# A change to a kernel

A Trainium2 kernel in raw Bass. Each change is traced through the code before it is run; then its result is given, and at the end why.

## The inputs

From the reference program:

~~~python
kernel_name = 'mk_gnn_resnorm_d1_gnn_r32_bd027d'
_drawn_inputs = setup_inputs
def setup_inputs(seed: int=0):
    np.random.seed(seed)
    _w = jnp.asarray
    def _rec_inputs():
        import jax
        import jax.numpy as jnp
        _gk = jax.random.key(seed)
        x = -0.000202 + 1 * jax.random.normal(jax.random.fold_in(_gk, 1), (50000, 128), jnp.float32)
        _s = jax.random.randint(jax.random.fold_in(_gk, 2), (12500,), 0, 50000, jnp.int32)
        _d = jax.random.randint(jax.random.fold_in(_gk, 3), (12500,), 0, 50000, jnp.int32)
        _loop = jnp.arange(50000, dtype=jnp.int32)
        src = jnp.concatenate([_s, _d, _loop])
        dst = jnp.concatenate([_d, _s, _loop])
        _o = jnp.argsort(dst, stable=True)
        src = src[_o]
        dst = dst[_o]
        return (x, src, dst)
    x, src, dst = _rec_inputs()
    def _L0_gnn_setup():
        import jax, jax.numpy as jnp
        import numpy as np
        NUM_LAYERS = 4
        HIDDEN = 128
        N_NODES = 50000
        N_EDGES = 25000
        def _gru_cell(inp, h, w_ih, w_hh, b_ih, b_hh):
            gi = inp @ w_ih.T + b_ih
            gh = h @ w_hh.T + b_hh
            i_r, i_z, i_n = jnp.split(gi, 3, axis=-1)
            h_r, h_z, h_n = jnp.split(gh, 3, axis=-1)
            r = jax.nn.sigmoid(i_r + h_r)
            z = jax.nn.sigmoid(i_z + h_z)
            n = jnp.tanh(i_n + r * h_n)
            return (1.0 - z) * n + z * h
        key = jax.random.key(seed)
        ks = jax.random.split(key, 8)
        s = 1.0 / np.sqrt(HIDDEN)
        node_embed = jax.random.normal(ks[0], (N_NODES, HIDDEN), dtype=jnp.float32)
        edge_index = jax.random.randint(ks[1], (2, N_EDGES), 0, N_NODES, dtype=jnp.int64)
        weight = jax.random.normal(ks[2], (NUM_LAYERS, HIDDEN, HIDDEN), dtype=jnp.float32) * s
        w_ih = jax.random.normal(ks[3], (3 * HIDDEN, HIDDEN), dtype=jnp.float32) * s
        w_hh = jax.random.normal(ks[4], (3 * HIDDEN, HIDDEN), dtype=jnp.float32) * s
        b_ih = jax.random.normal(ks[5], (3 * HIDDEN,), dtype=jnp.float32) * s
        b_hh = jax.random.normal(ks[6], (3 * HIDDEN,), dtype=jnp.float32) * s
        return {'node_embed': node_embed, 'edge_index': edge_index, 'weight': weight, 'w_ih': w_ih, 'w_hh': w_hh, 'b_ih': b_ih, 'b_hh': b_hh}
    _L0_gnn_all = _L0_gnn_setup()
    _L0_gnn_in = {k: v for k, v in _L0_gnn_all.items() if k in ('weight', 'w_ih', 'w_hh', 'b_ih', 'b_hh')}
    del _L0_gnn_all
    return {'x': x, 'src': src, 'dst': dst, 'L0_gnn_weight': _L0_gnn_in['weight'], 'L0_gnn_w_ih': _L0_gnn_in['w_ih'], 'L0_gnn_w_hh': _L0_gnn_in['w_hh'], 'L0_gnn_b_ih': _L0_gnn_in['b_ih'], 'L0_gnn_b_hh': _L0_gnn_in['b_hh']}
def setup_inputs(seed=0):
    import zlib
    import numpy as np
    out = dict(_drawn_inputs(seed))
    spreads = {}
    factors = {}
    for name, (base, spread) in spreads.items():
        noise = np.random.default_rng([zlib.crc32(name.encode()), seed]).standard_normal(out[name].shape)
        drawn = base * np.exp(spread * noise) if base else spread * noise
        out[name] = jnp.asarray(drawn.astype(out[name].dtype))
    for name, factor in factors.items():
        out[name] = (out[name] * factor).astype(out[name].dtype)
    return out
~~~

## The kernel

This version passes the check below. Parts that the changes do not touch are left out, as marked.

~~~python
from contextlib import ExitStack
import concourse.bass as bass
from concourse import mybir
F32 = mybir.dt.float32
F32R = mybir.dt.float32r
I32 = mybir.dt.int32
U8 = mybir.dt.uint8
ALU = mybir.AluOpType
ACT = mybir.ActivationFunctionType
P = 128
BANK = 512
D = 128
ROWS = 125
SIXTEENTHS = 112
RPP = 4
BLK = ROWS * RPP
CP = ROWS
COLS = RPP * CP
SP = ROWS + 1
HPITCH = COLS + 2
PARTS = (slice(0, SIXTEENTHS), slice(SIXTEENTHS, ROWS))
SPANS = ((0, 42), (42, 84), (84, SP))
TILES = len(SPANS)
WIDTHS = tuple(RPP * (min(hi, ROWS) - lo) for lo, hi in SPANS)
FROM = tuple(RPP * lo for lo, hi in SPANS)
SELW = RPP * SP
CAP = TILES * P
HALF = COLS // 2
RING = 5
UNROLL = 10
# ... lines 31 to 63 left out
def build(nc, x, src, dst, weight, w_ih, w_hh, b_ih, b_hh, out):
    N = x.shape[0]
    E = src.shape[0]
    L = weight.shape[0]
    NB = N // BLK
    GROUPS = NB // UNROLL
    TURNS = NB // RING
# ... lines 71 to 73 left out
    assert TILES * FROM[1] == SELW and NB * BLK == N and GROUPS * UNROLL == NB and EP * EC == E and NCH * CHUNK == E and NB <= P and EP <= P
    assert WIN >= FINE + max(WIDTHS) + P + 1
    edge_sum = nc.dram_tensor("edge_sum", [N, D], F32, kind="Internal").ap()
    states = [x] + [nc.dram_tensor(f"state_{l}", [N, D], F32, kind="Internal").ap() for l in range(1, L)]
    columns = [None] + [nc.dram_tensor(f"columns_{l}", [NB, P, COLS], F32, kind="Internal").ap() for l in range(1, L)]
    def rows_of(t, b):
        v = t.rearrange("(b p k) f -> b p (k f)", p=ROWS, k=RPP)
        return v[bass.ds(b, 1), :, :].rearrange("b p m -> (b p) m")
# ... lines 82 to 84 left out
    with ctx:
# ... lines 86 to 89 left out
        def sem(name):
            return ctx.enter_context(nc.semaphore(name))
        ident = sb("ident", [P, P])
# ... lines 93 to 100 left out
        wf_hi = sb("wf_hi", [P, L, 3 * D], F32R)
        wf_lo = sb("wf_lo", [P, L, 3 * D], F32R)
# ... lines 103 to 114 left out
        words = [2 * EC + 1 + TILES * (3 * WIN + 1) + 2 * TILES * NB + 7 * CAP + (2 * L + 9) * D +
                 3 * CHUNK + (3 + RPP) * D]
# ... lines 117 to 143 left out
        before = sb("before", [CHUNK, CHUNK])
# ... lines 145 to 155 left out
        zeros = early(RPP * D)[0:ROWS, :]
# ... lines 157 to 160 left out
        hT = sb("hT", [P, RING, COLS])
        h_hi = sb("h_hi", [P, RING * HPITCH], F32R)
        h_lo = sb("h_lo", [P, RING * HPITCH], F32R)
        aggT = sb("aggT", [P, COLS])
        a_hi = sb("a_hi", [P, RING, COLS], F32R)
        a_lo = sb("a_lo", [P, RING, COLS], F32R)
        rg = sb("rg", [P, COLS])
        zg = sb("zg", [P, COLS])
        narg = sb("narg", [P, COLS])
        diff = sb("diff", [P, COLS])
        newT = sb("newT", [P, RING, COLS])
        o_rows = sb("o_rows", [ROWS, RING, RPP * D])
        x_rows = sb("x_rows", [ROWS, RING, RPP * D])
        y_rows = sb("y_rows", [ROWS, UNROLL, RPP * D])
        new_flat = newT[:, :, :].rearrange("p r n -> p (r n)")
# ... lines 176 to 181 left out
        bn = sb("bn", [ROWS, UNROLL, RPP, 6])
        mv = sb("mv", [ROWS, UNROLL, RPP, 4])
        veps = sb("veps", [ROWS, UNROLL, RPP])
        rstd = sb("rstd", [ROWS, UNROLL, RPP])
        nmr = sb("nmr", [ROWS, UNROLL, RPP])
        mhalf = sb("mhalf", [ROWS, RING, RPP])
        pH = ps("pH", BANK)
        pA = ps("pA", 2 * BANK)
        pR = ps("pR", BANK)
# ... lines 191 to 193 left out
        pO = ps("pO", BANK)
        def spaced(bank):
            return bank[:, 0:RPP * SP].rearrange("p (k r) -> p k r", k=RPP)
        sums_of = spaced(pA)[:, :, 0:ROWS]
        sel_at = [RPP * sum(hi - lo for lo, hi in SPANS[:j]) for j in range(TILES + 1)]
        def bank_of_rows(l, u):
            return (pO, pH)[u % 2 if l == L - 1 else 0]
        def n_bank(u):
            return (pIN[:, 0:COLS], pA[:, BANK:BANK + COLS])[u % 2]
        def part_of(parts, u):
            at = u % RING * HPITCH
            return parts[:, at:at + COLS]
        def spread(parts, u):
            whole = parts[:, :]
            return bass.AP(whole.tensor, u % RING * HPITCH, [whole.ap[0], [ROWS, RPP], [1, SP]])
        def by_rows(cols):
            return cols.rearrange("p (k r) -> p k r", k=RPP)
        def of_rows(cols, j):
            return by_rows(cols)[:, :, SPANS[j][0]:min(SPANS[j][1], ROWS)]
        def sums_of_tile(bank, j):
            return spaced(bank)[:, :, SPANS[j][0]:SPANS[j][1]]
        def sums_of_rows(bank, j):
            return spaced(bank)[:, :, SPANS[j][0]:min(SPANS[j][1], ROWS)]
        def first_bank(j):
            return (pA, pA[:, BANK:2 * BANK], pIN)[j]
        def selection(u, j):
            return sel[:, u % 2, sel_at[j]:sel_at[j + 1]].rearrange("p (k r) -> p k r", k=RPP)
# ... lines 221 to 242 left out
        s_store = [sem(f"rows_stored_{u}") for u in range(RING)]
# ... lines 244 to 246 left out
        s_hhi = sem("h_high_parts")
# ... lines 248 to 251 left out
        s_ahi = sem("agg_high_parts")
# ... lines 253 to 261 left out
        s_R = sem("r_product")
        s_Z = sem("z_product")
        s_HN = sem("hn_product")
        s_IN = sem("in_product")
        s_r = sem("r_gate")
        s_z = sem("z_gate")
        s_n = sem("n_gate")
        s_t1 = sem("r_times_hn")
        s_t2 = sem("n_argument")
        s_d = sem("h_minus_n")
        s_e = sem("z_times_difference")
        s_new = sem("new_state")
        s_pO = sem("state_transposed_back")
        s_o = sem("rows_ready")
        s_y = sem("residual_added")
        s_bn = sem("row_stats")
        s_mv = sem("row_moments")
        s_eps = sem("variance_plus_eps")
# ... lines 280 to 285 stand in the diff
        s_flag = sem("checks_added_up")
        s_count = sem("valid_edges_counted")
        s_sum0 = sem("edge_sum_cleared")
        s_eld = [sem(f"edge_rows_loaded_{l}") for l in range(L)]
        s_ego = [sem(f"edge_rows_gathered_{l}") for l in range(L)]
        s_ediag = sem("destinations_on_diagonal")
        s_ebc = sem("destinations_broadcast")
        s_esum = sem("edge_row_summed")
        s_ev = sem("edge_row_vector_steps")
        s_esc = sem("edge_row_scattered")
        s_agld = sem("edge_sums_loaded")
        block = ctx.enter_context(nc.Block())
        def blocks(eng, step):
            for u in range(UNROLL):
                step(0, u, u == 0, False)
            with eng.Fori(1, GROUPS - 1) as i:
                for u in range(UNROLL):
                    step(i, u, False, False)
            for u in range(UNROLL):
                step(GROUPS - 1, u, False, u == UNROLL - 1)
        def after(i, u, k=1):
            i, u = i + (u + k) // UNROLL, (u + k) % UNROLL
            return UNROLL * i + u, u, i
        def on_from(l, i, u, k):
# ... lines 310 to 312 left out
            if l < L - 1:
                return l + 1, (u + k) % UNROLL, (u + k) % UNROLL, 0
# ... lines 315 to 323 left out
        def landed(l, u, t):
            return s_gath[u % RING], 16 * TILES * (TURNS * l + t + 1 if u % RING else (TURNS - 1) * l + t)
# ... lines 326 to 329 left out
        def turn(i, u):
            return UNROLL // RING * i + u // RING
        def half_done(i, u, at):
# ... lines 333 to 335 left out
            hi, hu = i + first // UNROLL, first % UNROLL
            if isinstance(hi, int) and hi < 0:
                return None
            return slice(hu, hu + RING), turn(hi, hu)
        def exists(i, u, k):
            return not isinstance(i, int) or UNROLL * i + u + k < NB
        def exists_before(i, u, k):
            return not isinstance(i, int) or UNROLL * i + u >= k
# ... lines 344 to 348 left out
        def _(sp):
# ... lines 350 to 359 left out
            def load_x(b, u):
                for part in PARTS:
                    sp.dma_start(x_rows[part, u % RING, :], rows_of(x, b)[part, :]).then_inc(s_xld[u % RING], 16)
            for u in range(RING):
                load_x(u, u)
            def indices(b, u):
                sp.dma_start(idx[:, u % RING, :],
                             edge_src[:, bass.ds(b, 1), :].rearrange("p o j -> p (o j)")).then_inc(s_idx[u % RING], 16)
            def load_columns(l, b, u):
                sp.dma_start(hT[:, u % RING, :], columns_of(columns[l], b)).then_inc(s_load[u % RING], 16)
            def store_columns(l, b, u):
                sp.wait_ge(s_new, l * NB + b + 1)
                sp.nop(nofuse=True)
                sp.dma_start(columns_of(columns[l + 1], b), newT[:, u % RING, :]).then_inc(s_cstore[u % RING], 16)
            def store(l, b, u, in_place=False):
                sp.wait_ge(s_o, l * NB + b + 1)
                sp.nop(nofuse=True)
                to = out if l == L - 1 else states[l + 1]
# ... lines 378 to 383 stand in the diff
                        sp.wait_ge(s_pH, NB)
                        for u in range(RING):
                            load_x(u, u)
                    for j in range(TILES):
                        sp.wait_ge(s_gath0[j], 16 * (l + 1))
                    sp.wait_ge(*landed(l, 1, 0))
                    sp.nop(nofuse=True)
                    for c in range(RING, RING + 2):
                        indices(c, c)
                    def step(i, u, first, last):
                        b = UNROLL * i + u
                        if exists(i, u, RING + 2) or (l < L - 1 and exists(i, u, 2)):
                            cb, cu, ci = after(i, u, 2)
                            if unsplit(l, cb):
                                sp.wait_ge(*landed(l, cu, turn(ci, cu)))
# ... lines 399 to 402 left out
                        if l < L - 1:
                            if exists_before(i, u, 2):
                                store(l, *after(i, u, -2)[:2])
                            if exists_before(i, u, 1):
                                store_columns(l, *after(i, u, -1)[:2])
                        elif exists_before(i, u, ROWLAG) and exists(i, u, RING - ROWLAG):
# ... lines 409 to 411 left out
                        if l == 0 and exists(i, u, RING):
                            sp.wait_ge(s_pH, b + 1)
                            sp.nop(nofuse=True)
                            load_x(b + RING, u)
                        if l and exists(i, u, RING):
                            sp.wait_ge(s_d, l * NB + b + 1)
                            sp.nop(nofuse=True)
                            load_columns(l, b + RING, u)
                        if l == L - 1 and exists_before(i, u, OUTLAG):
                            store(l, *after(i, u, -OUTLAG)[:2])
                        if l < L - 1 and not exists(i, u, RING):
                            sp.wait_ge(s_d, l * NB + b + 1)
                            sp.wait_ge(s_cstore[u % RING], 16 * (TURNS * l + 1))
                            load_columns(l + 1, u % RING, u)
                    blocks(sp, step)
# ... lines 427 to 433 stand in the diff
                                sp.wait_ge(s_olast, RING - k + 1)
                            store(l, NB - k, UNROLL - k, True)
                for u in range(RING):
                    sp.wait_ge(s_store[u], 32 * TURNS * L)
                    sp.wait_ge(s_cstore[u], 16 * TURNS * (L - 1))
            def general_path():
                sp.wait_ge(s_pH, PRE)
                for u in range(RING):
                    sp.wait_ge(s_xld[u], 32)
                for l in range(L):
                    if l:
                        sp.wait_ge(s_store[0], 32 * NB * l)
                    with sp.Fori(0, NB) as b:
                        sp.dma_start(rows_of(edge_sum, b), zeros[:, :]).then_inc(s_sum0, 16)
                    sp.wait_ge(s_sum0, 16 * NB * (l + 1))
# ... lines 449 to 459 left out
                    def one(b, first):
                        if not (first and l == 0):
                            sp.wait_ge(s_store[0], 32 * (l * NB + b))
                            sp.nop(nofuse=True)
                        sp.dma_start(x_rows[:, 0, :], rows_of(states[l], b)).then_inc(s_load[0], 16)
                        if l == L - 1:
                            for part in PARTS:
                                sp.dma_start(x_rows[part, 1, :], rows_of(x, b)[part, :]).then_inc(s_xld[0], 16)
                        sp.dma_start(y_rows[:, 1, :], rows_of(edge_sum, b)).then_inc(s_agld, 16)
                        store(l, b, 0)
                    one_by_one(sp, one)
                sp.wait_ge(s_store[0], 32 * NB * L)
# ... lines 472 to 478 left out
        def _(pool):
            nc.gpsimd.memset(dst_i[:, EC:EC + 1], N).then_inc(s_const, 1)
            nc.gpsimd.memset(ones[:, :], 1.0).then_inc(s_const, 1)
            nc.gpsimd.memset(ident[:, :], 0.0).then_inc(s_zero, 1)
            nc.gpsimd.iota(node_of_col[:, :], [[FROM[1], TILES], [1, RPP], [RPP, SP // TILES]], base=0, channel_multiplier=0,
# ... lines 484 to 491 left out
            nc.gpsimd.affine_select(out=ident[:, :], in_=ident[:, :], compare_op=ALU.not_equal, fill=1.0, base=0,
# ... lines 493 to 497 left out
            for parts in (h_hi, h_lo):
                pads = parts[:, :].bitcast(F32).rearrange("p (r c) -> p r c", c=HPITCH)[:, :, COLS:HPITCH]
# ... lines 500 to 518 left out
            for l, whole in enumerate((rg, zg, narg, diff)):
                nc.gpsimd.tensor_tensor(wf_lo[:, l, :], whole[:, 0:3 * D], wf_hi[:, l, :].bitcast(F32),
                                        ALU.subtract).then_inc(s_wlo, 1)
            last_node = pool.to_reg(N - 1)
            def split_h(l, b, u, behind=None, whole=False, ready=1):
                cols = slice(0, COLS if whole or not halved(l) else HALF)
                pool.wait_ge(s_hhi, l * NB + b + ready)
# ... lines 526 to 533 left out
            def gather(l, b, u, t, used):
                g = l * NB + b
                if used:
                    pl, pb = (l - 1, NB - RING + b) if isinstance(b, int) and b < RING else (l, b - RING)
                    if unsplit(pl, pb):
                        pool.wait_ge(s_pA, pl * NB + pb + 1)
                    else:
                        pool.wait_ge(s_glo, split_blocks(pl, pb) + 1)
                if isinstance(b, int) and b < RING and l == 0:
                    pool.wait_ge(s_v, V_IDX)
                else:
                    pool.wait_ge(s_idx[u % RING], 16 * (TURNS * l + t))
                pool.nop(nofuse=True)
                for j in range(TILES):
                    pool.indirect_dma_start(
                        out=gath[:, u % RING, j, :], out_offset=None, in_=states[l],
# ... lines 550 to 556 left out
            def fast_path():
                for l in range(L):
                    def step(i, u, first, last):
                        b = UNROLL * i + u
                        if first and l:
                            for v in range(RING):
                                pool.wait_ge(s_store[v], 32 * TURNS * l)
# ... lines 564 to 573 left out
                        if exists(i, u, RING) and not (l == L - 1 and opening(i) and u < RING + 1):
                            gather(l, b + RING, u, turn(i, u) + 1, True)
                    blocks(pool, step)
                    if l == L - 1:
                        root(slice(RING, UNROLL - LATE), TURNS - 1)
                        root(slice(UNROLL - LATE, UNROLL), TURNS)
            def general_path():
                for l in range(L):
                    def edge_row(r, first):
# ... lines 583 to 585 left out
                        for frm, at, to in ((states[l], e_src, e_rows), (edge_sum, e_dst, e_old)):
# ... lines 587 to 609 left out
        def _(pe):
# ... lines 611 to 617 left out
            for l in range(L):
                nc.tensor.transpose(pH[:, l * D:(l + 1) * D], w_in[:, l, :], ident[:, :])
            for c in range(3):
                nc.tensor.transpose(pO[:, c * D:(c + 1) * D], wih_in[:, c, :], ident[:, :])
            for c in range(3):
                last = nc.tensor.transpose(pR[:, c * D:(c + 1) * D], whh_in[:, c, :], ident[:, :])
            last.then_inc(s_wt, 1)
            pe.wait_ge(s_wtc, 3)
            for l, bank in enumerate((pZ, pHN, pIN, pH)):
                nc.tensor.matmul(bank[:, 0:3 * D], wT[:, l, :], wihT[:, :], start=True, stop=True).then_inc(s_wf, 1)
# ... lines 628 to 630 left out
            def turn_h(g, u, loaded, loads, start):
                pe.wait_ge(loaded, 16 * loads)
                at_least(s_hhi, g, start)
                for k in range(RPP):
                    last = nc.tensor.transpose(pH[:, k * CP:k * CP + ROWS], x_rows[:, u % RING, k * D:(k + 1) * D],
                                               ident[0:ROWS, 0:ROWS])
# ... lines 637 to 641 left out
            def keep_busy(count):
                for _ in range(count):
                    nc.tensor.matmul(pH[:, 0:COLS], ident_r[:, :], part_of(h_hi, 0), start=True, stop=True)
            pe.wait_ge(s_identr, 1)
            pe.wait_ge(s_hhi, PRE)
# ... lines 647 to 649 left out
            for j in range(TILES):
                last = nc.tensor.transpose(pA[:, BANK + j * NB:BANK + (j + 1) * NB],
                                           slot_src[0:NB, j * P:(j + 1) * P], ident[0:NB, 0:NB])
            last.then_inc(s_tab, 1)
            pe.wait_ge(s_v, V_SLOTS)
            for j in range(TILES):
                last = nc.tensor.transpose(pA[:, j * NB:(j + 1) * NB], slot_dl[0:NB, j * P:(j + 1) * P], ident[0:NB, 0:NB])
# ... lines 657 to 660 left out
            nc.tensor.matmul(pR[0:1, 0:1], checks[0:EP, :], ones[0:EP, 0:1], start=True, stop=True).then_inc(s_flag, 1)
            keep_busy(WARMING[2])
            def sum_edges(l, b, u, i, start):
# ... lines 664 to 666 left out
                if unsplit(l, b):
                    pe.wait_ge(*landed(l, u, turn(i, u)))
# ... lines 669 to 679 left out
            def product(l, u, bank, c, sides, begins=True, ends=True):
                passes = []
                for side in sides:
                    x_hi, x_lo, w_hi, w_lo = {
                        "in": (a_hi[:, u % RING, :], a_lo[:, u % RING, :], wf_hi[:, l, c * D:(c + 1) * D], wf_lo[:, l, c * D:(c + 1) * D]),
                        "state": (part_of(h_hi, u), part_of(h_lo, u), whh_hi[:, c * D:(c + 1) * D], whh_lo[:, c * D:(c + 1) * D])}[side]
                    passes += [(w_hi, x_hi), (w_hi, x_lo), (w_lo, x_hi)]
                for k, (w, xx) in enumerate(passes):
                    last = nc.tensor.matmul(bank, w, xx, start=begins and k == 0,
                                            stop=ends and k == len(passes) - 1)
                return last
            def r_on_state(l, b, u, start, halves, ready=1):
                g = l * NB + b
                pe.wait_ge(s_hlo, g + ready)
                if halves:
                    pe.wait_ge(s_hlov, g + 1 - NB)
                at_least(s_r, g, start)
                product(l, u, pR[:, 0:COLS], 0, ("state",), True, False)
            def hn_on_state(l, b, u, start):
                at_least(s_t1, l * NB + b, start)
                product(l, u, pHN[:, 0:COLS], 2, ("state",)).then_inc(s_HN, 1)
            def z_on_state(k):
                x, w = ((h_hi, whh_hi), (h_lo, whh_hi), (h_hi, whh_lo))[k]
                nc.tensor.matmul(pZ[:, 0:COLS], w[:, D:2 * D], part_of(x, 0), start=k == 0, stop=False)
            def sum_first(l, start):
                at_least(s_agg, l * NB, start)
                if l:
                    keep_busy(AWAKE[0])
                    at_least(s_e, l * NB, start)
                pe.wait_ge(s_sel, l * NB + 1)
                for j in range(TILES):
                    pe.wait_ge(s_gath0[j], 16 * (l + 1))
                    nc.tensor.matmul(sums_of_tile(first_bank(j), j), gath[:, 0, j, :], selection(0, j).bitcast(F32),
                                     start=True, stop=True).then_inc(s_pA if ends(j) else s_pA0, 1)
                    if l:
# ... lines 715 to 722 stand in the diff
                product(l, u, n_bank(u), 2, ("in",)).then_inc(s_IN, 1)
            def z_product(l, b, u, start):
                at_least(s_e, l * NB + b, start)
                product(l, u, pZ[:, 0:COLS], 1, ("in", "state")).then_inc(s_Z, 1)
            def z_on_sums(l, u):
                product(l, u, pZ[:, 0:COLS], 1, ("in",), False, True).then_inc(s_Z, 1)
            def turn_back(l, b, u, start, added=None):
                g = l * NB + b
                pe.wait_ge(s_new, g + 1)
                if l == L - 1:
                    if start:
                        pe.wait_ge(s_o, l * NB)
                    elif added is not None:
                        pe.wait_ge(s_y, added)
                else:
                    at_least(s_o, g, start and l == 0)
                bank = bank_of_rows(l, u)
                for k in range(RPP):
                    last = nc.tensor.transpose(bank[0:ROWS, k * D:(k + 1) * D], newT[:, u % RING, k * CP:k * CP + ROWS],
                                               ident[:, :])
                last.then_inc(s_pO, 1)
            def fast_path():
                for l in range(L):
                    def step(i, u, first, last):
                        b = UNROLL * i + u
# ... lines 748 to 761 left out
                            sum_edges(l, u + 1, u + 1, 0, False)
                        elif not ramp and exists(i, u, 2):
                            sum_edges(l, *after(i, u, 2), False)
                        if start:
                            turn_h(PRE, PRE, s_xld[PRE % RING], 2, False)
                        if first and l:
                            z_on_sums(l, u)
                        else:
                            z_product(l, b, u, start)
                        if ramp and u == 3:
                            sum_edges(l, 5, 5, 0, False)
                        if not first:
                            pb, pu, _ = after(i, u, -1)
                            turn_back(l, pb, pu, isinstance(i, int) and pb == 0,
                                      pb - 1 if exists_before(i, u, 3) else None)
                        if l == 0 and exists(i, u, 4):
                            nb, nu, ni = after(i, u, 4)
                            turn_h(nb, nu, s_xld[nu % RING], 2 * (turn(ni, nu) + 1), False)
                        if last:
                            turn_back(l, b, u, False, b - 1)
                    blocks(pe, step)
            def general_path():
                for l in range(L):
                    def edge_row(r, first):
                        k = l * NCH + r
                        pe.wait_ge(s_ediag, k + 1)
                        nc.tensor.matmul(pZ[0:CHUNK, 0:CHUNK], ones[0:CHUNK, 0:CHUNK], e_diag[:, :],
                                         start=True, stop=True).then_inc(s_ebc, 1)
                        pe.wait_ge(s_ev, 5 * k + 2)
                        pe.wait_ge(s_ego[l], 2 * 16 * (r + 1))
                        nc.tensor.matmul(pHN[0:CHUNK, 0:D], e_same[:, :], e_rows[:, :],
                                         start=True, stop=True).then_inc(s_esum, 1)
                    edge_row(0, True)
                    with pe.Fori(1, NCH) as r:
                        edge_row(r, False)
                    def one(b, first):
                        start = first and l == 0
# ... lines 799 to 802 left out
                        for k in range(RPP):
                            last = nc.tensor.transpose(pA[:, k * SP:k * SP + ROWS], y_rows[:, 1, k * D:(k + 1) * D],
                                                       ident[0:ROWS, 0:ROWS])
# ... lines 806 to 820 left out
        def _(act):
            act.wait_ge(s_const, 7)
            nc.scalar.activation(gate[:, :], ones[:, 0:1], ACT.Sigmoid)
            nc.scalar.copy(ident_r[:, :], ident[:, :]).then_inc(s_identr, 1)
            act.wait_ge(s_wt, 1)
            nc.scalar.copy(wT[:, :, :].rearrange("p l d -> p (l d)"), pH[:, 0:L * D]).then_inc(s_wtc, 1)
            nc.scalar.copy(wihT[:, :], pO[:, 0:3 * D]).then_inc(s_wtc, 1)
            nc.scalar.copy(whh_hi[:, :], pR[:, 0:3 * D]).then_inc(s_wtc, 1)
            for l, bank in enumerate((pZ, pHN, pIN, pH)):
                act.wait_ge(s_wf, l + 1)
                nc.scalar.copy(wf_hi[:, l, :], bank[:, 0:3 * D]).then_inc(s_wfc, 1)
                nc.scalar.copy((rg, zg, narg, diff)[l][:, 0:3 * D], bank[:, 0:3 * D]).then_inc(s_full, 1)
            def copy_turned(g, u):
                act.wait_ge(s_pH, g + 1)
                nc.scalar.copy(hT[:, u % RING, :], pH[:, 0:COLS]).then_inc(s_hT, 1)
                nc.scalar.copy(part_of(h_hi, u), pH[:, 0:COLS]).then_inc(s_hhi, 1)
            copy_turned(0, 0)
            act.wait_ge(s_v, V_KEYS)
            nc.scalar.copy(tmp_c[0:NB, :, 0:live(0)[0]], tmp_a[0:NB, :, 0:live(0)[0]]).then_inc(s_ahead, 1)
            for c in range(1, PRE):
                copy_turned(c, c)
            def high_h(l, b, u, loads):
                if l == 0:
                    copy_turned(b, u)
                else:
                    act.wait_ge(s_load[u % RING], 16 * loads)
                    nc.scalar.copy(part_of(h_hi, u), hT[:, u % RING, :]).then_inc(s_hhi, 1)
            def high_gathered(l, b, u, t):
                act.wait_ge(*landed(l, u, t))
                nc.scalar.copy(g_hi[:, u % 2, :, :].rearrange("p j d -> p (j d)"),
                               gath[:, u % RING, :, :].rearrange("p j d -> p (j d)")).then_inc(s_ghi, 1)
            def widen(l, b, u):
# ... lines 853 to 855 left out
                nc.scalar.copy(sel[:, u % 2, :], sel8[:, bass.ds(b, 1), :].rearrange("p o c -> p (o c)")).then_inc(s_sel, 1)
            def high_part(l, b, u, summed=False):
                act.wait_ge(s_pA if summed else s_agg, l * NB + b + 1)
                nc.scalar.copy(by_rows(a_hi[:, u % RING, :]), sums_of if summed else by_rows(aggT[:, :])).then_inc(s_ahi, 1)
            def first_high_part(l, j):
                act.wait_ge(*of_first(j, s_agg0, s_agg, l))
                nc.scalar.copy(of_rows(a_hi[:, 0, :], j),
                               of_rows(aggT[:, :], j)).then_inc(s_ahi if ends(j) else s_ahi0, 1)
            def r_gate(l, b, u, start):
                g = l * NB + b
                if not start:
                    act.wait_ge(s_t1, g)
                act.wait_ge(s_R, g + 1)
                nc.scalar.activation(rg[:, :], pR[:, 0:COLS], ACT.Sigmoid, bias=bsum[:, 0:1]).then_inc(s_r, 1)
            def n_gate(l, b, u):
                act.wait_ge(s_t2, l * NB + b + 1)
                nc.scalar.activation(n_bank(u), narg[:, :], ACT.Tanh, bias=bih[:, 2:3]).then_inc(s_n, 1)
            def z_gate(l, b, u):
                act.wait_ge(s_Z, l * NB + b + 1)
                nc.scalar.activation(pZ[:, 0:COLS], pZ[:, 0:COLS], ACT.Sigmoid, bias=bsum[:, 1:2]).then_inc(s_z, 1)
            def rows_out(l, b, u, stored):
                act.wait_ge(s_pO, l * NB + b + 1)
# ... lines 878 to 883 stand in the diff
                    act.wait_ge(s_nmr, shifted)
                for k in range(part * RPP // 2, (part + 1) * RPP // 2):
                    last = nc.scalar.activation(o_rows[:, u % RING, k * D:(k + 1) * D], y_rows[:, u, k * D:(k + 1) * D],
                                                ACT.Identity, bias=nmr[:, u, k:k + 1], scale=rstd[:, u, k:k + 1])
                if part:
                    last.then_inc(s_o, 1)
            def normalise_in_place(u, shifted, columns):
                act.wait_ge(s_nmr, shifted)
                for k in range(columns):
                    row = y_rows[:, u, k * D:(k + 1) * D]
                    last = nc.scalar.activation(row, row, ACT.Identity, bias=nmr[:, u, k:k + 1], scale=rstd[:, u, k:k + 1])
                last.then_inc(s_o, 1)
            def fast_path():
                for l in range(L):
                    final = l == L - 1
                    lag = OUTLAG if final else 2
                    def earlier(t):
                        return None if l == 0 and isinstance(t, int) and t == 0 else TURNS * l + t
                    def rows(i, u):
                        if not final and exists_before(i, u, lag):
                            pb, pu, pi = after(i, u, -lag)
                            rows_out(l, pb, pu, earlier(turn(pi, pu)))
                    def normal(i, u, part):
                        if final and exists_before(i, u, lag):
                            pb, pu, pi = after(i, u, -lag)
                            normalise(pu, earlier(turn(pi, pu)), turn(pi, pu) + 1, part)
                    def step(i, u, first, last):
                        b = UNROLL * i + u
# ... lines 912 to 926 left out
                        if coming:
                            nl, nb, nu, ni = coming
                            high_h(nl, nb, nu, TURNS * (nl - 1) + turn(ni, nu) + 1)
                            if nl == l and not ramp:
                                if not opening(i) and not final:
                                    high_gathered(l, nb, nu, turn(ni, nu))
                                if not final:
# ... lines 934 to 941 left out
                            high_part(l, *after(i, u, 1)[:2])
                        if not ramp and exists(i, u, 2):
                            high_part(l, *after(i, u, 2)[:2])
                        z_gate(l, b, u)
                        if final and not ramp and exists(i, u, 3):
                            widen(l, *after(i, u, 3)[:2])
                        normal(i, u, 1)
                        if ramp and u != 1:
                            widen(l, {0: 2, 2: 5, 3: 6}[u], {0: 2, 2: 5, 3: 6}[u])
                        if ramp and u == 3:
                            high_part(l, 5, 5)
                        if opening(i) and not unsplit(l, b + 3):
                            high_gathered(l, *after(i, u, 3)[:2], turn(*after(i, u, 3)[:0:-1]))
                    blocks(act, step)
                    for k in range(lag, 0, -1):
# ... lines 957 to 964 stand in the diff
                    def one(b, first):
                        copy_turned(PRE + l * NB + b, 0)
                        high_part(l, b, 0)
                        r_gate(l, b, 0, first and l == 0)
                        n_gate(l, b, 0)
                        z_gate(l, b, 0)
                        if l < L - 1:
                            rows_out(l, b, 0, None if first and l == 0 else l * NB + b)
                        else:
                            for part in range(2):
                                normalise(0, l * NB + b, b + 1, part)
                    one_by_one(act, one)
            act.wait_ge(s_v, V_FLAG)
            flag = act.value_load(flag_i[0:1, 0:1])
            with act.If(flag == 0):
# ... lines 980 to 983 left out
        def _(dve):
# ... lines 985 to 1023 left out
            done(v.tensor_tensor(whh_lo[:, :], pR[:, 0:3 * D], whh_hi[:, :].bitcast(F32), ALU.subtract))
# ... lines 1025 to 1097 left out
            done(v.tensor_copy(flag_i[0:1, 0:1], pR[0:1, 0:1]))
# ... lines 1099 to 1103 left out
            def low_h(l, b, u):
                dve.wait_ge(s_hhi, l * NB + b + 1)
                v.tensor_tensor(part_of(h_lo, u)[:, HALF:COLS], hT[:, u % RING, HALF:COLS],
                                part_of(h_hi, u)[:, HALF:COLS].bitcast(F32), ALU.subtract).then_inc(s_hlov, 1)
            def low_part(l, b, u, summed=False):
                dve.wait_ge(s_ahi, l * NB + b + 1)
                if summed:
                    dve.wait_ge(s_pA, l * NB + b + 1)
                v.tensor_tensor(by_rows(a_lo[:, u % RING, :]), sums_of if summed else by_rows(aggT[:, :]), by_rows(a_hi[:, u % RING, :].bitcast(F32)),
                                ALU.subtract).then_inc(s_alo, 1)
            def aggregate(l, b, u, start=False):
# ... lines 1115 to 1117 left out
                dve.wait_ge(s_hhi, g + 1)
                dve.wait_ge(s_pA, g + 1)
                v.tensor_tensor(by_rows(aggT[:, :]), sums_of, by_rows(hT[:, u % RING, :]), ALU.add).then_inc(s_agg, 1)
            def first_aggregate(l, j, start):
                if j == 0 and not start:
                    dve.wait_ge(s_alo, l * NB)
                dve.wait_ge(s_hhi, l * NB + 1)
# ... lines 1125 to 1127 left out
            def first_low_part(l, j):
                dve.wait_ge(*of_first(j, s_ahi0, s_ahi, l))
                v.tensor_tensor(of_rows(a_lo[:, 0, :], j), of_rows(aggT[:, :], j),
                                of_rows(a_hi[:, 0, :].bitcast(F32), j), ALU.subtract).then_inc(s_alo if ends(j) else s_alo0, 1)
            def r_times_hn(l, b, u):
# ... lines 1133 to 1135 left out
                v.scalar_tensor_tensor(narg[:, :], pHN[:, 0:COLS], bhh[:, 2:3], rg[:, :],
# ... lines 1137 to 1145 left out
            def product(l, b, u):
                g = l * NB + b
                dve.wait_ge(s_z, g + 1)
                dve.wait_ge(s_d, g + 1)
                v.tensor_tensor(diff[:, :], pZ[:, 0:COLS], diff[:, :], ALU.mult).then_inc(s_e, 1)
            def new_state(l, b, u, stored=None, turned=None):
                g = l * NB + b
                if stored is not None:
                    dve.wait_ge(s_cstore[u % RING], 16 * stored)
                if turned is not None:
                    dve.wait_ge(s_pO, turned)
                dve.wait_ge(s_e, g + 1)
                v.tensor_tensor(newT[:, u % RING, :], diff[:, :], n_bank(u), ALU.add).then_inc(s_new, 1)
            def residual(b, u, xu, loads, written=None):
                dve.wait_ge(s_pO, (L - 1) * NB + b + 1)
                dve.wait_ge(s_xld[u % RING], 32 * loads)
                if written is not None:
                    dve.wait_ge(s_o, written)
                v.scalar_tensor_tensor(y_rows[:, u, :], x_rows[:, xu, :], 2.0,
                                       bank_of_rows(L - 1, u)[0:ROWS, 0:RPP * D], ALU.mult, ALU.add).then_inc(s_y, 1)
            def row_stats(b, u):
                dve.wait_ge(s_y, b + 1)
                for k in range(RPP):
# ... lines 1169 to 1187 left out
            def fast_path():
                for l in range(L):
                    final = l == L - 1
                    def renew(b, u, i):
                        g = l * NB + b
                        t = turn(i, u)
                        again = not (isinstance(t, int) and t == 0 and l == 0)
                        new_state(l, b, u, (TURNS * l + t if not final else TURNS * l) if again else None,
                                  g - RING + 1 if again else None)
                    def remainder(b, u, i):
                        later = not (isinstance(i, int) and i == 0)
                        residual(b, u, u % RING, TURNS + turn(i, u) + 1, l * NB + b - UNROLL + 1 if later else None)
                    def step(i, u, first, last):
                        b = UNROLL * i + u
# ... lines 1202 to 1213 left out
                        added = final and exists_before(i, u, ROWLAG)
                        half = half_done(i, u, RING + ROWLAG) if final else None
                        shifted = half_done(i, u, OUTLAG) if final else None
# ... lines 1217 to 1244 left out
                        if not opening(i) and exists(i, u, 3) and not final:
# ... lines 1246 to 1254 left out
                        product(l, b, u)
                        if coming and ramp:
                            low_h(*coming[:3])
                        if half:
                            variance(*half)
                        if ramp and u == 3:
                            low_part(l, 5, 5)
                        if opening(i) and not unsplit(l, b + 3):
                            low_gathered(l, *after(i, u, 3)[:2])
                        if added and ramp:
                            remainder(*after(i, u, -ROWLAG))
                            row_stats(*after(i, u, -ROWLAG)[:2])
                        if l == 0 and ramp:
                            select(RAMP + u)
                        if last:
# ... lines 1270 to 1275 stand in the diff
                            u = UNROLL - k
                            dve.wait_ge(s_nmr, turn(GROUPS - 1, u) + (1 if k > LATE else 2))
                            for c in range(RPP // 2, RPP):
                                row = y_rows[:, u, c * D:(c + 1) * D]
                                last = v.tensor_scalar(row, row, rstd[:, u, c:c + 1], nmr[:, u, c:c + 1], ALU.mult, ALU.add)
                            last.then_inc(s_olast, 1)
                        ahead = slice(RING, UNROLL - LATE), TURNS - 1
                        late = slice(UNROLL - LATE, UNROLL), TURNS
                        moments(*ahead, NB - LATE)
                        squared_difference(*ahead)
                        variance(*ahead)
                        for k in range(LATE, 0, -1):
                            remainder(NB - k, UNROLL - k, GROUPS - 1)
                            row_stats(NB - k, UNROLL - k)
                        shift(*ahead)
# ... lines 1291 to 1298 left out
            def general_path():
                dve.wait_ge(s_zero, 9)
                v.memset(pA[:, 0:SELW], 0.0).then_inc(s_clear, 1)
                for l in range(L):
                    def edge_row(r, first):
# ... lines 1304 to 1307 left out
                        v.tensor_scalar(e_diag[:, :], ident[0:CHUNK, 0:CHUNK], e_dstf[:, :], None,
# ... lines 1309 to 1323 left out
                    def one(b, first):
# ... lines 1325 to 1329 left out
                        for work in (difference, product, new_state):
# ... lines 1331 to 1364 left out
~~~

## The check

Each version is built for the chip and then run in the instruction-level simulator with its race detector on. The run must end, and the outputs must be finite and agree with the reference within bounds. A version can fail by a data race, a semaphore race, a deadlock, NaN or inf, wrong values, a read of memory that it has not written, or a refusal by the build. The simulator fills memory that was never written with NaN and refuses most reads of bytes that still belong to an earlier tile. The race detector takes semaphore waits and drains, with what follows from them, as order. Queue order serves between TensorE's matmuls and transposes, except in the row-tile case below; on another engine it does not order a compute instruction's write after an earlier compute instruction's read, whatever the distance. It also counts as data races, when nothing orders them, two engines on one PSUM bank and 32-partition quadrant, reads included; two matmuls from different row tiles of one tiling mode into one bank and quadrant; and two Pool instructions in which different Q7 cores both read or both write the same 16 partitions, the cores being counted from each operand's start partition. A wait on an engine's compute instruction covers its earlier compute instructions. Most reads of SBUF or PSUM bytes last written under another tensor's name are refused, padding included.

## Change 1, to the kernel above

~~~diff
--- before.py
+++ after.py
@@ -280,6 +280,7 @@
         s_rstd = sem("rstd_made")
         s_nmr = sem("shift_made")
         s_olast = sem("last_rows_ready_by_vector")
+        s_ohalf = sem("half_of_last_block_rows_copied_by_vector")
         s_zero = sem("gather_buffers_cleared")
         s_idx = [sem(f"block_indices_copied_{u}") for u in range(RING)]
         s_clear = sem("sums_cleared")
@@ -378,6 +379,11 @@
                 for part in PARTS:
                     rows = y_rows[part, u, :] if in_place else o_rows[part, u % RING, :]
                     sp.dma_start(rows_of(to, b)[part, :], rows).then_inc(s_store[u % RING], 16)
+            def store_last(l):
+                sp.wait_ge(s_o, (l + 1) * NB)
+                sp.wait_ge(s_ohalf, l + 1)
+                sp.dma_start(rows_of(states[l + 1], NB - 1)[PARTS[0], :],
+                             o_rows[PARTS[0], (NB - 1) % RING, :]).then_inc(s_store[(NB - 1) % RING], 16)
             def fast_path():
                 for l in range(L):
                     if l == L - 1:
@@ -427,7 +433,7 @@
                     if l < L - 1:
                         store(l, NB - 2, UNROLL - 2)
                         store_columns(l, NB - 1, UNROLL - 1)
-                        store(l, NB - 1, UNROLL - 1)
+                        store_last(l)
                     else:
                         for k in range(OUTLAG, 0, -1):
                             if k <= RING:
@@ -715,8 +721,12 @@
                         z_on_state(j)
                         keep_busy(AWAKE[1 + j])
             def r_on_sums(l, b, u):
+                bank = pR[:, 0:COLS]
+                pe.wait_ge(s_ahi, l * NB + b + 1)
+                nc.tensor.matmul(bank, wf_hi[:, l, 0:D], a_hi[:, u % RING, :], start=False, stop=False)
+                nc.tensor.matmul(bank, wf_lo[:, l, 0:D], a_hi[:, u % RING, :], start=False, stop=False)
                 pe.wait_ge(s_alo, l * NB + b + 1)
-                product(l, u, pR[:, 0:COLS], 0, ("in",), False, True).then_inc(s_R, 1)
+                nc.tensor.matmul(bank, wf_hi[:, l, 0:D], a_lo[:, u % RING, :], start=False, stop=True).then_inc(s_R, 1)
             def n_on_sums(l, b, u, reused):
                 if reused is not None:
                     pe.wait_ge(s_new, reused)
@@ -878,6 +888,15 @@
                 if stored is not None:
                     act.wait_ge(s_store[u % RING], 32 * stored)
                 nc.scalar.copy(o_rows[:, u % RING, :], pO[0:ROWS, 0:RPP * D]).then_inc(s_o, 1)
+            def last_rows_out(l, stored):
+                u = (NB - 1) % RING
+                act.wait_ge(s_pO, (l + 1) * NB)
+                act.wait_ge(s_store[u], 32 * stored)
+                nc.scalar.copy(o_rows[:, u, 0:2 * D], pO[0:ROWS, 0:2 * D]).then_inc(s_o, 1)
+                act.wait_ge(s_o, (l + 1) * NB)
+                act.wait_ge(s_ohalf, l + 1)
+                act.dma_start(rows_of(states[l + 1], NB - 1)[PARTS[1], :],
+                              o_rows[PARTS[1], u, :]).then_inc(s_store[u], 16)
             def normalise(u, stored, shifted, part):
                 if part == 0:
                     act.wait_ge(s_store[u % RING], 32 * stored)
@@ -957,8 +976,10 @@
                         pb, pu, pi = after(GROUPS, 0, -k)
                         if final:
                             normalise_in_place(pu, turn(pi, pu) + (1 if k > LATE else 2), RPP if k > RING else RPP // 2)
+                        elif k > 1:
+                            rows_out(l, pb, pu, earlier(turn(pi, pu)))
                         else:
-                            rows_out(l, pb, pu, earlier(turn(pi, pu)))
+                            last_rows_out(l, earlier(turn(pi, pu)))
             def general_path():
                 act.wait_ge(s_hlo, PRE)
                 for l in range(L):
@@ -1270,6 +1291,11 @@
                             renew(b, u, i)
                             if coming:
                                 low_h(*coming[:3])
+                            if not final:
+                                dve.wait_ge(s_pO, (l + 1) * NB)
+                                dve.wait_ge(s_store[u % RING], 32 * (TURNS * (l + 1) - 1))
+                                v.tensor_copy(o_rows[:, u % RING, 2 * D:RPP * D],
+                                              pO[0:ROWS, 2 * D:RPP * D]).then_inc(s_ohalf, 1)
                     blocks(dve, step)
                     if final:
                         def last_rows(k):
~~~

### Trace

1. The hunks in order.
- New semaphore `s_ohalf`.
- SP gains `store_last(l)`: waits on `s_o` and `s_ohalf`, then one DMA of `o_rows[PARTS[0], (NB-1)%RING]` to `states[l+1]`, +16 on `s_store`.
- SP calls `store_last(l)` in place of `store(l, NB-1, UNROLL-1)` for l < L-1.
- PE `r_on_sums`: three matmuls into `pR` written out, the two `a_hi` passes behind a new wait on `s_ahi`, the `a_lo` pass behind `s_alo`.
- ACT gains `last_rows_out`: copies `pO[0:ROWS, 0:2*D]` to `o_rows`, then issues the `PARTS[1]` DMA itself.
- ACT epilogue: k = 1 calls `last_rows_out` when not final.
- DVE, last step of a non-final layer: copies `pO[0:ROWS, 2*D:RPP*D]` to `o_rows`, +1 on `s_ohalf`.

2. Constants. N = 50000, BLK = 500, NB = 100, GROUPS = 10, TURNS = 20, L = 4, RING = 5. Block 99 has u = 9 and ring slot 4. `pO = ps("pO", BANK)` is 512 fp32 columns, one 2 KiB bank. `bank_of_rows(l, u)` gives `pO` for l = 0, 1, 2. The changed lines run only in `fast_path`, except `r_on_sums` and the creation of `s_ohalf`; the lines that fill `checks`, from which `flag` comes, are left out, and the fast path is taken as the one these inputs run.

3. `r_on_sums`, values. The old `product(..., ("in",), False, True)` issued (w_hi, x_hi), (w_hi, x_lo), (w_lo, x_hi) with `start` false throughout. The new code issues (wf_hi, a_hi), (wf_lo, a_hi), (wf_hi, a_lo): the same three terms, with columns `0:D` for c = 0, `start=False`, and `stop=True` on the last. `r_on_state` opens the group with `product(..., True, False)`. Only the order of the fp32 additions changes. Operands keep the F32R type and shapes [128,128] by [128,500].

4. `r_on_sums`, order. Is `a_hi` written before the two early matmuls? `high_part` writes it with `.then_inc(s_ahi, 1)` once a block; for a first block `first_high_part` increments `s_ahi` when `ends(j)`, and a wait on that ACT instruction covers the earlier tiles. For l = 0, b = 0 the wait is 1; for l = 1, b = 50 it is 151; for l = 3, b = 99 it is 400. `low_part` uses the same count, `l * NB + b + 1`, so the value is reachable, and `s_alo` already followed from it. No new cycle arises.

5. Is `wf_lo` ready for the second matmul, now ahead of the `s_alo` wait? Pool writes it with `.then_inc(s_wlo, 1)`. PE first passes `pe.wait_ge(s_hlo, g + ready)` in `r_on_state`; the wait on `s_wlo` and the increment of `s_hlo` are in lines left out, so this is not decided here.

6. `s_store[4]` counts. Each block stored adds 32. Old: SP issued both parts of block 99. New: SP adds 16 and ACT adds 16, so each layer still adds 32 × 20 = 640. The final `sp.wait_ge(s_store[u], 32 * TURNS * L)` = 2560 and Pool's `32 * TURNS * l` = 640, 1280, 1920 remain full counts over both DMAs. The waits seen on this semaphore are multiples of 32 that include both.

7. Reuse of slot 4 of `o_rows`. ACT: `after(GROUPS, 0, -1)` gives i = 9, u = 9, `turn` = 2·9 + 1 = 19, `earlier(19)` = 20l + 19, never None; the wait is 608 for l = 0, 1248 for l = 1, 1888 for l = 2. DVE: 32 × (20(l+1) − 1) gives the same three numbers. At 608 the stores of blocks 4, 9, …, 94 have landed. SP stores block 94 at step 96 after `s_o` ≥ 95, which ACT supplies at its step 96 without anything from DVE's last step. Both writers are ordered after the earlier DMA read.

8. Deadlock at the end of a layer? DVE runs `renew(99)`, raising `s_new` to 100(l+1), then waits `s_pO` ≥ 100(l+1). PE's last `turn_back` needs `s_new` ≥ g+1 and `at_least(s_o, g, ...)` with g = 100l + 99. ACT supplies that in `rows_out` for block 98 (k = 2), which needs `s_pO` ≥ 100l + 99 and the store of block 93. None of these lies behind DVE's new copy. ACT's wait on `s_ohalf` ≥ l+1 is met by that copy. `s_ohalf` has one incrementer, once per layer, reaching 1, 2, 3.

9. The two DMAs. Each reads all 512 columns of slot 4, half written by ACT and half by DVE. SP waits `s_o` ≥ 100(l+1) and `s_ohalf` ≥ l+1; ACT waits on the same pair before `act.dma_start`, its own copy included. Partitions 0:112 and 112:125 go to disjoint DRAM rows. A plain fp32 copy from the ACT queue is a legal HWDGE DMA. The SBUF writes, columns 0:256 and 256:512, are disjoint.

10. Next write of `pO`. PE's `turn_back` for block 0 of layer l+1 waits on `s_o` ≥ 100(l+1), which covers only ACT's half. DVE's read is covered through `pe.wait_ge(s_new, g + 1)`: that `new_state` comes later on DVE than the copy, and a wait on an engine's compute instruction covers its earlier compute instructions. This hazard is closed.

11. The two reads of `pO`. ACT: `act.wait_ge(s_pO, (l + 1) * NB)`, `act.wait_ge(s_store[u], 32 * stored)`, then `nc.scalar.copy(o_rows[:, u, 0:2 * D], pO[0:ROWS, 0:2 * D])`. DVE: `dve.wait_ge(s_pO, (l + 1) * NB)`, the same `s_store` value, then `v.tensor_copy(..., pO[0:ROWS, 2 * D:RPP * D])`. Columns 0:256 and 256:512 lie in the same bank; partitions 0:125 cover all four quadrants for both engines. Does anything order one read after the other? ACT waits on `s_ohalf` only after its copy. DVE has no wait on `s_o` before its copy, and the trigger `s_pO` ≥ 100 itself follows only from `s_o` ≥ 99, the copy of block 98. An earlier DVE wait cannot cover ACT's copy: `renew(99)` precedes `s_pO` = 100, and between it and the copy stands only `low_h`, whose `s_hhi` wait refers to a `high_h` issued inside ACT's steps, before the epilogue. Conversely ACT's waits before its copy name only PE and DMA increments that do not follow DVE's copy. The Trainium skill, "PSUM — Partial Sum Buffer", states that a ScalarE read and a VectorE read on one bank and quadrant collide even at disjoint columns, and the check counts such a pair as a data race. The two reads are released by the same increment and are unordered.

12. Weighing. The build has no evident ground to refuse: one small semaphore is added and all operands are legal. Steps 3, 4 and 6 to 10 close; step 5 rests on omitted lines. The fault of step 11 has no ordering edge on any schedule and is met at the end of layer 0, when `s_pO` reaches 100. The run is expected to stop there with a data race, a PSUM bank conflict between ACT and DVE on `pO`.

Verdict before the run: it fails with a data race (chance of passing: 4 in 100).

### Result

The version failed with a data race.

~~~text
PsumBankConflict: PSUM bank conflict (core 0): DVE READ(pO) and the earlier Activation READ(pO) both use PSUM bank 7, partitions 0-31, and nothing orders them: the earlier instruction is Activation instruction #909 and engine DVE is only synchronized with Activation instructions through #908.
Prior Instruction I-11398 : ACT TensorCopy wait:S[rows_stored_4]>=608 out=[dt.float32@o_rows_set+2048:[[2560, 125], [1, 256]]] in=[dt.float32@pO_set:[[512, 125], [1, 256]]]  update:S[rows_ready]++1
Current Instruction I-14626 : DVE TensorCopy wait:S[rows_stored_4]>=608 out=[dt.float32@o_rows_set+2304:[[2560, 125], [1, 256]]] in=[dt.float32@pO_set+256:[[512, 125], [1, 256]]]  update:S[half_of_last_block_rows_copied_by_vector]++1
~~~

## Trying a fix

Step 11 found this fault: Activation #909, columns 0:256 of `pO` in bank 7, and the DVE read at `pO_set+256` are both released by `s_pO`, while DVE is ordered only through #908. A repair must separate the quadrants or order the reads; splitting by quadrants keeps both engines unordered.

~~~diff
--- before.py
+++ after.py
@@ -893,5 +893,5 @@
                 act.wait_ge(s_pO, (l + 1) * NB)
                 act.wait_ge(s_store[u], 32 * stored)
-                nc.scalar.copy(o_rows[:, u, 0:2 * D], pO[0:ROWS, 0:2 * D]).then_inc(s_o, 1)
+                nc.scalar.copy(o_rows[0:P // 2, u, :], pO[0:P // 2, 0:RPP * D]).then_inc(s_o, 1)
                 act.wait_ge(s_o, (l + 1) * NB)
                 act.wait_ge(s_ohalf, l + 1)
@@ -1295,6 +1295,6 @@
                                 dve.wait_ge(s_pO, (l + 1) * NB)
                                 dve.wait_ge(s_store[u % RING], 32 * (TURNS * (l + 1) - 1))
-                                v.tensor_copy(o_rows[:, u % RING, 2 * D:RPP * D],
-                                              pO[0:ROWS, 2 * D:RPP * D]).then_inc(s_ohalf, 1)
+                                v.tensor_copy(o_rows[P // 2:ROWS, u % RING, :],
+                                              pO[P // 2:ROWS, 0:RPP * D]).then_inc(s_ohalf, 1)
                     blocks(dve, step)
                     if final:
~~~

ACT now reads partitions 0:64 and DVE 64:125, so no quadrant of bank 7 is shared. Together they fill all 125 rows and 512 columns, and both DMAs already wait for both copies. No wait or count changes, so no new deadlock is expected. The remaining risk is a second fault hidden by the first stop: the early `wf_lo` matmul, whose order rests likely on left-out lines, or later layers. Chance of passing: 87 in 100.

The patched version passed the check.

The run confirms that the separated reads pass, together with the rest of change 1; the patched version was not run on a chip. The patch cures the fault without adding a wait: ACT reads quadrants 0 and 1, DVE quadrants 2 and 3. It gives up the split by columns, so each engine now copies 512 columns over about half the rows. The run does not test `r_on_sums` alone. The try named only separate quadrants or an order between the reads as repairs; reads in separate banks would not collide either.

## Why change 1 failed

The deciding rule is in the check's description and in the Trainium skill, "PSUM — Partial Sum Buffer": two engines on one bank and quadrant collide, reads included, even at disjoint columns. Before the change ACT alone read `pO` at the end of layers 0 to 2; DVE's `residual` reads it only in the last layer.

A chip would be harmed where the two reads overlap, which the shared trigger makes likely: that page reports status 1004 and wrong data for colliding readers (not run on a chip).

The trace in hindsight. Step 11 decided the case, and it holds. Step 2 took the fast path as given; the failing instructions settle that it runs. Step 5 left the order of `wf_lo` open; the patched version keeps the same `r_on_sums` and passed, so that doubt is closed for the check. Step 8 relied on `at_least`, and step 11 on the position of `high_h` in ACT's steps, both partly in left-out lines. The trace named no second fault, and the run of the patched version showed none.

To carry over. When the evacuation of a PSUM tile is split by columns between ScalarE and VectorE, check whether both halves lie in one bank and quadrant. If so, and nothing orders the two reads, split the partitions at a quadrant boundary, use separate banks, or put a wait between the reads. The same rule holds for any two of TensorE, ScalarE and VectorE on one bank and quadrant, reads and writes alike. Where a half moves to another bank, order that bank's other writers and readers around it.
